# Causal grouped-query attention gated by a LoRA mixture feed-forward, with residual

A Trainium2 kernel in raw Bass, and a series of changes to it. Each change is traced through the code, then its result is given.

`project` normalises x, forms rotated q and k as three bf16 parts each, v, the LoRA inputs and the routing weights. `attend` runs 16 steps, one per batch and KV head. In each step the tensor engine issues 24 score groups, 12 value groups, 12 feed-forward products and, save in the last step, the 48 row-maximum products of the next, while scalar takes exponentials, vector the maxima, Pool the LoRA inputs and the normalised output, and sync the transfers. Most step buffers have two halves chosen by `par`, scores and maxima alternate PSUM slots, and counting semaphores, some given a starting credit, order the hand-overs between engines inside the steps. `finish` multiplies the attention output by Wo, gates it with Silu of the feed-forward output and adds x.

## The inputs

The reference program's inputs, by name, type and shape:

~~~text
L0_attn_hidden_states: float32 [2, 1024, 512]
L0_attn_Wq: float32 [512, 512]
L0_attn_Wk: float32 [128, 512]
L0_attn_Wv: float32 [128, 512]
L0_attn_Wo: float32 [512, 512]
L0_ffn_base_w: float32 [512, 512]
L0_ffn_base_b: float32 [512]
L0_ffn_A: float32 [64, 512]
L0_ffn_B: float32 [16, 512, 64]
L0_ffn_router_w: float32 [16, 512]
~~~

## The kernel

This version passes the check below.

~~~python
from contextlib import ExitStack
import numpy as np
import concourse.bass as bass
from concourse import mybir
ALU = mybir.AluOpType
ACT = mybir.ActivationFunctionType
AX_X = mybir.AxisListType.X
F32 = mybir.dt.float32
BF16 = mybir.dt.bfloat16
P = 128
BANK = 512
BATCH, SEQ, HID = 2, 1024, 512
HEADS, KV_HEADS, HEAD_DIM = 32, 8, 16
HALF = HEAD_DIM // 2
GROUP = HEADS // KV_HEADS
RANK, EXPERTS = 64, 16
TOKENS = BATCH * SEQ
TILES = TOKENS // P
KC = HID // P
CHUNK = BANK
CHUNKS = TOKENS // CHUNK
CT = CHUNK // P
QT = SEQ // P
STEPS = BATCH * KV_HEADS
ZC = EXPERTS * RANK // P
MASKED = -1.0e38
SCALE = HEAD_DIM ** -0.5
LN_EPS = 1e-5
TOP_EPS = 1e-6
LORA_SCALING = 32.0 / 64.0
QUERY_PARTS = (0, 0, 0, 1, 1, 2)
KEY_PARTS = (0, 1, 2, 0, 1, 0)
TERMS = len(QUERY_PARTS) * HEAD_DIM
SHIFT_PARTS = 2
ROWS = TERMS + SHIFT_PARTS
POSITIONS = [(c, j, max(0, P * j - BANK * c)) for c in range(SEQ // BANK) for j in range((c + 1) * BANK // P)]
NPOS = len(POSITIONS)
LAST_OF_HALF = [max(v for v, p in enumerate(POSITIONS) if p[0] == c) for c in range(2)]
FIRST_OF_HALF = [min(v for v, p in enumerate(POSITIONS) if p[0] == c) for c in range(2)]
MAX_UNITS = [(i, h, k0, min(BANK, P * (i + 1) - k0), k0 + BANK >= P * (i + 1))
             for i in range(QT) for h in range(GROUP) for k0 in range(0, P * (i + 1), BANK)]
NMAX = len(MAX_UNITS)
MAX_AT = range(2, 10)
FFN_AT = {0: [0, 1], 1: [2, 3], NPOS - 2: [4, 5, 6, 7], NPOS - 1: [8, 9, 10, 11]}
TRANSPOSE_AT = 5
def plan_tensor_engine():
    items = []
    for v, (c, j, q0) in enumerate(POSITIONS):
        stages = FFN_AT.get(v, [])
        half = len(stages) // 2
        spread = v in MAX_AT
        for pair in range(2):
            items.append((v, pair, None, 2 * (BANK - q0), spread))
            items += [(v, None, f, 4 * BANK, spread) for f in stages[half * pair:half * (pair + 1)]]
        if v:
            items.append((v - 1, None, None, 4 * (BANK - POSITIONS[v - 1][2]), spread))
    items.append((NPOS - 1, None, None, 0, False))
    columns = sum(cost for *_, cost, spread in items if spread)
    reads = [w + 64 for _, _, _, w, _ in MAX_UNITS]
    plan, m, spent = [], 0, 0
    for v, pair, stage, cost, spread in items:
        lo = m
        if spread:
            while m < NMAX and sum(reads[:m]) <= sum(reads) * spent / columns:
                m += 1
            spent += cost
        elif spent:
            m = NMAX
        plan.append((v, pair, stage, lo, m))
    return plan
P_SLOTS = 3
S_CREDIT = 2
PE_PLAN = plan_tensor_engine()
START = 1
P_CREDIT = 3
def project(nc, T, DR):
    with ExitStack() as ctx:
        def sb(name, shape, dt=F32):
            return ctx.enter_context(nc.sbuf_tensor(name, shape, dt))
        def sem(name):
            return ctx.enter_context(nc.semaphore(name))
        ps = ctx.enter_context(nc.psum_tensor("prj_ps", [P, 8, BANK], F32))
        x = sb("x", [P, 2, CT, HID])
        xnT = sb("xnT", [P, 2, KC, CHUNK])
        wq = sb("wq", [P, KC, HID])
        wk = sb("wk", [P, KC, KV_HEADS * HEAD_DIM])
        wvr = sb("wvr", [P, KC, KV_HEADS * HEAD_DIM + EXPERTS])
        wa = sb("wa", [P, KC, P])
        cos = sb("cos", [P, SEQ])
        sin = sb("sin", [P, SEQ])
        stats = sb("stats", [P, CT, 6])
        mv = sb("mv", [P, CT, 2])
        std = sb("std", [P, CT])
        rstd = sb("rstd", [P, CT])
        prod = sb("prod", [P, 4, CHUNK])
        rot = sb("rot", [P, 2, 2, CHUNK])
        parts = sb("parts", [P, 2, 3, 2, CHUNK], BF16)
        spare = T["oT"][:, :, :].rearrange("p t n -> p (t n)")
        def take(*shape):
            nonlocal spare
            n = int(np.prod(shape))
            names = "abcd"[:len(shape)]
            v = spare[:, 0:n]
            spare = spare[:, n:]
            if len(shape) > 1:
                v = v.rearrange(f"p ({' '.join(names)}) -> p {' '.join(names)}", **dict(zip(names, shape)))
            return v
        rest = take(2, 2, CHUNK)
        logit = take(TILES, EXPERTS)
        rt = take(10, TILES, EXPERTS)
        rs = take(8, TILES)
        place = take(TILES, EXPERTS)
        combT = take(2, P)
        x_in = [sem(f"x_in{i}") for i in range(2)]
        w_in = sem("w_in")
        w2_in = sem("w2_in")
        rope_in = sem("rope_in")
        masks_made = sem("masks_made")
        ln_step = sem("ln_step")
        var_ready = sem("var_ready")
        std_ready = sem("std_ready")
        xn_ready = sem("xn_ready")
        tr_done = sem("tr_done")
        xt_ready = sem("xt_ready")
        xd_out = [sem(f"xd_out{i}") for i in range(2)]
        qk_proj = sem("qk_proj")
        rope_read = sem("rope_read")
        rope_add = sem("rope_add")
        hi_ready = sem("hi_ready")
        rest_ready = sem("rest_ready")
        mid_ready = sem("mid_ready")
        low_ready = sem("low_ready")
        parts_out = [sem(f"parts_out{i}") for i in range(2)]
        va_proj = sem("va_proj")
        va_read = sem("va_read")
        rt_step = sem("rt_step")
        shifted = sem("shifted")
        expd = sem("expd")
        comb_ready = sem("comb_ready")
        comb_tr = sem("comb_tr")
        comb_copied = sem("comb_copied")
        comb_out = sem("comb_out")
        NR = 3
        block = ctx.enter_context(nc.Block())
        def rot_rows(r):
            return P if r % NR < 2 else KV_HEADS * HALF
        @block.sync
        def _(sp):
            def load_x(ck):
                if ck >= 2:
                    sp.wait_ge(tr_done, ck - 1)
                sp.dma_start(x[:, ck % 2], DR["x"][CHUNK * ck:CHUNK * (ck + 1), :].rearrange(
                    "(t p) n -> p t n", p=P)).then_inc(x_in[ck % 2], 16)
            load_x(0)
            for dst, src in ((wq, "wq"), (wk, "wk"), (wvr, "wvr"), (wa, "wa")):
                sp.dma_start(dst[:, :, :], DR[src].rearrange("(c p) n -> p c n", p=P)).then_inc(w_in, 16)
            load_x(1)
            sp.dma_start(cos[:, :], DR["cos"]).then_inc(rope_in, 16)
            sp.dma_start(sin[:, :], DR["sin"]).then_inc(rope_in, 16)
            for dst, src in ((T["base"], "base"), (T["wB"], "wB"), (T["wo"], "wo")):
                sp.dma_start(dst[:, :, :], DR[src].rearrange("(c p) n -> p c n", p=P)).then_inc(w2_in, 16)
            sp.dma_start(T["bias"][:, :], DR["bias"].to_broadcast([P, HID])).then_inc(w2_in, 16)
            for ck in range(CHUNKS):
                b, off = divmod(ck * CHUNK, SEQ)
                sp.wait_ge(xt_ready, KC * (ck + 1))
                for t in range(CT):
                    sp.dma_start(DR["xn_tiles"][CT * ck + t],
                                 xnT[:, ck % 2, :, P * t:P * (t + 1)]).then_inc(xd_out[ck % 2], 16)
                if ck + 2 < CHUNKS:
                    load_x(ck + 2)
                for k in range(NR):
                    r = NR * ck + k
                    rows = rot_rows(r)
                    for part, ready in enumerate((hi_ready, mid_ready, low_ready)):
                        sp.wait_ge(ready, r + 1)
                        for o in range(2):
                            if k < 2:
                                dst = DR["q_parts"][part, b, 16 * k:16 * k + 16, HALF * o:HALF * (o + 1),
                                                    off:off + CHUNK]
                            else:
                                dst = DR["k_parts"][b, :, part, HALF * o:HALF * (o + 1), off:off + CHUNK]
                            sp.dma_start(dst, parts[0:rows, r % 2, part, o, :]).then_inc(parts_out[r % 2], 16)
            for half in range(2):
                sp.wait_ge(comb_copied, half + 1)
                sp.dma_start(DR["combine"][half * P:(half + 1) * P, :], combT[:, half, :]).then_inc(comb_out, 16)
            sp.wait_ge(comb_out, 32)
            sp.wait_ge(w2_in, 64)
            n0, n1 = (NR * CHUNKS + 1) // 2, NR * CHUNKS // 2
            sp.wait_ge(parts_out[0], 96 * n0)
            sp.wait_ge(parts_out[1], 96 * n1)
            for i in range(2):
                sp.wait_ge(xd_out[i], 16 * CT * CHUNKS // 2)
        @block.gpsimd
        def _(pool):
            ident, identb, seen, late = T["ident"], T["identb"], T["max_mask"], T["exp_mask"]
            pool.memset(ident[:, :], 0.0).then_inc(masks_made, 1)
            pool.memset(seen[:, :], 0.0).then_inc(masks_made, 1)
            pool.memset(late[:, :], 0.0).then_inc(masks_made, 1)
            pool.memset(rt[:, 9], 0.0).then_inc(masks_made, 1)
            pool.wait_ge(masks_made, 4)
            pool.affine_select(out=ident[:, :], in_=ident[:, :], compare_op=ALU.not_equal, fill=1.0, base=0,
                               pattern=[[-1, P]], channel_multiplier=1).then_inc(masks_made, 1)
            pool.affine_select(out=seen[:, BANK - P:BANK], in_=seen[:, BANK - P:BANK], compare_op=ALU.is_ge,
                               fill=MASKED, base=0, pattern=[[-1, P]], channel_multiplier=1).then_inc(masks_made, 1)
            pool.affine_select(out=late[:, :], in_=late[:, :], compare_op=ALU.is_ge, fill=MASKED, base=0,
                               pattern=[[1, P]], channel_multiplier=-1).then_inc(masks_made, 1)
            pool.iota(place[:, :, :], pattern=[[0, TILES], [-1, EXPERTS]], base=EXPERTS, channel_multiplier=0,
                      allow_small_or_imprecise_dtypes=True).then_inc(masks_made, 1)
            pool.wait_ge(masks_made, 5)
            pool.tensor_copy(identb[:, :], ident[:, :]).then_inc(masks_made, 1)
            for r in range(NR * CHUNKS):
                rows, s = rot_rows(r), r % 2
                pool.wait_ge(hi_ready, r + 1)
                if r >= 2:
                    pool.wait_ge(low_ready, r - 1)
                pool.tensor_tensor(rest[0:rows, s], rot[0:rows, s], parts[0:rows, s, 0],
                                   ALU.subtract).then_inc(rest_ready, 1)
                pool.wait_ge(mid_ready, r + 1)
                pool.wait_ge(rest_ready, r + 1)
                pool.tensor_tensor(parts[0:rows, s, 2], rest[0:rows, s], parts[0:rows, s, 1],
                                   ALU.subtract).then_inc(low_ready, 1)
        @block.tensor
        def _(pe):
            def product(out, lhsT, rhs):
                for c in range(KC):
                    ins = pe.matmul(out, lhsT(c), rhs(c), start=(c == 0), stop=(c == KC - 1))
                return ins
            pe.wait_ge(masks_made, 9)
            for ck in range(CHUNKS):
                s = ck % 2
                if ck:
                    pe.wait_ge(va_read, 3 * ck)
                    pe.wait_ge(rope_read, NR * ck)
                for t in range(CT):
                    pe.wait_ge(xn_ready, CT * ck + t + 1)
                    for c in range(KC):
                        ins = pe.transpose(ps[:, c, P * t:P * (t + 1)], x[:, s, t, P * c:P * (c + 1)],
                                           T["ident"][:, :])
                ins.then_inc(tr_done, 1)
                if ck == 0:
                    pe.wait_ge(w_in, 64)
                pe.wait_ge(xt_ready, KC * (ck + 1))
                for k in range(2):
                    if ck:
                        pe.wait_ge(rope_read, NR * (ck - 1) + k + 1)
                    for o in range(2):
                        ins = product(ps[:, 4 + 2 * k + o, :],
                                      lambda c: wq[:, c, P * (2 * k + o):P * (2 * k + o + 1)],
                                      lambda c: xnT[:, s, c, :])
                    ins.then_inc(qk_proj, 1)
                product(ps[:, 0, :], lambda c: wk[:, c, :], lambda c: xnT[:, s, c, :]).then_inc(qk_proj, 1)
                product(ps[:, 1, :], lambda c: wa[:, c, :], lambda c: xnT[:, s, c, :]).then_inc(va_proj, 1)
                W = KV_HEADS * HEAD_DIM + EXPERTS
                for t in range(CT):
                    ins = product(ps[:, 2 + t // 2, W * (t % 2):W * (t % 2 + 1)],
                                  lambda c: xnT[:, s, c, P * t:P * (t + 1)], lambda c: wvr[:, c, :])
                    if t % 2:
                        ins.then_inc(va_proj, 1)
            pe.wait_ge(comb_ready, 1)
            pe.wait_ge(va_read, 3 * CHUNKS)
            for half in range(2):
                ins = pe.transpose(ps[:, half, 0:P],
                                   rt[:, 8, 8 * half:8 * half + 8, :].rearrange("p t e -> p (t e)"), T["ident"][:, :])
            ins.then_inc(comb_tr, 1)
        @block.scalar
        def _(act):
            def root(ck):
                act.wait_ge(var_ready, ck + 1)
                if ck:
                    act.wait_ge(xn_ready, CT * ck)
                act.activation(std[:, :], mv[:, :, 1], ACT.Sqrt).then_inc(std_ready, 1)
            root(0)
            for ck in range(CHUNKS):
                s = ck % 2
                b, off = divmod(ck * CHUNK, SEQ)
                act.wait_ge(tr_done, ck + 1)
                if ck >= 2:
                    act.wait_ge(xd_out[s], 16 * CT * (ck // 2))
                for c in range(2):
                    act.copy(xnT[:, s, c, :], ps[:, c, :]).then_inc(xt_ready, 1)
                if ck + 1 < CHUNKS:
                    root(ck + 1)
                for k in range(NR):
                    r = NR * ck + k
                    rows, q = rot_rows(r), r % 2
                    act.wait_ge(rope_add, 2 * (r + 1))
                    if r >= 2:
                        act.wait_ge(parts_out[q], 96 * (r // 2))
                    act.copy(parts[0:rows, q, 0], rot[0:rows, q]).then_inc(hi_ready, 1)
                    act.wait_ge(rest_ready, r + 1)
                    act.copy(parts[0:rows, q, 1], rest[0:rows, q]).then_inc(mid_ready, 1)
                act.wait_ge(va_proj, 3 * ck + 1)
                act.copy(T["hT"][:, CHUNK * ck:CHUNK * (ck + 1)], ps[:, 1, :]).then_inc(va_read, 1)
                W, V = KV_HEADS * HEAD_DIM + EXPERTS, KV_HEADS * HEAD_DIM
                for d in range(2):
                    act.wait_ge(va_proj, 3 * ck + 2 + d)
                    pair = ps[:, 2 + d, 0:2 * W].rearrange("p (t n) -> p t n", t=2)
                    tile = off // P + 2 * d
                    for t in range(2):
                        ins = act.copy(T["v"][:, b, :, tile + t, :],
                                       pair[:, t, 0:V].rearrange("p (g d) -> p g d", g=KV_HEADS))
                    ins = act.copy(logit[:, CT * ck + 2 * d:CT * ck + 2 * d + 2, :], pair[:, :, V:W])
                    ins.then_inc(va_read, 1)
            act.wait_ge(shifted, 1)
            act.activation(rt[:, 1], rt[:, 0], ACT.Exp).then_inc(expd, 1)
            act.wait_ge(comb_tr, 1)
            for half in range(2):
                act.copy(combT[:, half, :], ps[:, half, 0:P]).then_inc(comb_copied, 1)
        @block.vector
        def _(dve):
            ln = [0]
            def norm_chunk(ck):
                s = ck % 2
                dve.wait_ge(x_in[s], 16 * (ck // 2 + 1))
                if ck:
                    dve.wait_ge(xn_ready, CT * ck)
                for t in range(CT):
                    dve.bn_stats(stats[:, t, :], x[:, s, t, :]).then_inc(ln_step, 1)
                ln[0] += CT
                dve.wait_ge(ln_step, ln[0])
                for t in range(CT):
                    dve.bn_aggr(mv[:, t, :], stats[:, t, :]).then_inc(ln_step, 1)
                ln[0] += CT
                dve.wait_ge(ln_step, ln[0])
                dve.tensor_scalar(mv[:, :, 1], mv[:, :, 1], LN_EPS, None, ALU.add).then_inc(var_ready, 1)
                dve.wait_ge(std_ready, ck + 1)
                dve.reciprocal(rstd[:, :], std[:, :]).then_inc(ln_step, 1)
                ln[0] += 1
                dve.wait_ge(ln_step, ln[0])
                for t in range(CT):
                    dve.tensor_scalar(x[:, s, t, :], x[:, s, t, :], mv[:, t, 0:1], rstd[:, t:t + 1],
                                      ALU.subtract, ALU.mult).then_inc(xn_ready, 1)
            norm_chunk(0)
            for ck in range(CHUNKS):
                s = ck % 2
                off = ck * CHUNK % SEQ
                dve.wait_ge(tr_done, ck + 1)
                if ck >= 2:
                    dve.wait_ge(xd_out[s], 16 * CT * (ck // 2))
                for c in range(2, KC):
                    dve.tensor_copy(xnT[:, s, c, :], ps[:, c, :]).then_inc(xt_ready, 1)
                if ck + 1 < CHUNKS:
                    norm_chunk(ck + 1)
                if ck == 0:
                    dve.wait_ge(rope_in, 32)
                for k in range(NR):
                    r = NR * ck + k
                    rows, q = rot_rows(r), r % 2
                    dve.wait_ge(qk_proj, r + 1)
                    if r:
                        dve.wait_ge(rope_add, 2 * r)
                    if k < 2:
                        first, second, lo = ps[:, 4 + 2 * k, :], ps[:, 5 + 2 * k, :], 0
                    else:
                        first, second, lo = ps[0:rows, 0, :], ps[rows:2 * rows, 0, :], rows
                    ct, st = cos[0:rows, off:off + CHUNK], sin[0:rows, off:off + CHUNK]
                    ct2, st2 = cos[lo:lo + rows, off:off + CHUNK], sin[lo:lo + rows, off:off + CHUNK]
                    dve.tensor_tensor(prod[0:rows, 0], first, ct, ALU.mult)
                    dve.tensor_tensor(prod[0:rows, 1], second, st2, ALU.mult)
                    dve.tensor_tensor(prod[0:rows, 2], second, ct2, ALU.mult)
                    dve.tensor_tensor(prod[0:rows, 3], first, st, ALU.mult).then_inc(rope_read, 1)
                    dve.wait_ge(rope_read, r + 1)
                    if r >= 2:
                        dve.wait_ge(rest_ready, r - 1)
                        dve.wait_ge(hi_ready, r - 1)
                    dve.tensor_tensor(rot[0:rows, q, 0], prod[0:rows, 0], prod[0:rows, 1],
                                      ALU.subtract).then_inc(rope_add, 1)
                    dve.tensor_tensor(rot[0:rows, q, 1], prod[0:rows, 2], prod[0:rows, 3],
                                      ALU.add).then_inc(rope_add, 1)
            steps = [0]
            def link(ins):
                steps[0] += 1
                ins.then_inc(rt_step, 1)
                dve.wait_ge(rt_step, steps[0])
            def wide(a):
                return a.unsqueeze(2).to_broadcast([P, TILES, EXPERTS])
            dve.wait_ge(va_read, 3 * CHUNKS)
            link(dve.tensor_reduce(rs[:, 0], logit[:, :, :], AX_X, ALU.max))
            dve.tensor_tensor(rt[:, 0], logit[:, :, :], wide(rs[:, 0]), ALU.subtract).then_inc(shifted, 1)
            dve.wait_ge(expd, 1)
            link(dve.tensor_reduce(rs[:, 1], rt[:, 1], AX_X, ALU.add))
            link(dve.reciprocal(rs[:, 2], rs[:, 1]))
            link(dve.tensor_tensor(rt[:, 2], rt[:, 1], wide(rs[:, 2]), ALU.mult))
            dve.wait_ge(masks_made, 9)
            for best, weights in ((0, 2), (1, 4)):
                link(dve.tensor_reduce(rs[:, 3 + best], rt[:, weights], AX_X, ALU.max))
                link(dve.tensor_tensor(rt[:, 5], rt[:, weights], wide(rs[:, 3 + best]), ALU.is_equal))
                link(dve.tensor_tensor(rt[:, 5], rt[:, 5], place[:, :, :], ALU.mult))
                link(dve.tensor_reduce(rs[:, 5], rt[:, 5], AX_X, ALU.max))
                link(dve.tensor_tensor(rt[:, 6 + best], rt[:, 5], wide(rs[:, 5]), ALU.is_equal))
                if best == 0:
                    link(dve.scalar_tensor_tensor(out=rt[:, 4], in0=rt[:, 6], scalar=-2.0, in1=rt[:, 2],
                                                  op0=ALU.mult, op1=ALU.add))
            link(dve.scalar_tensor_tensor(out=rs[:, 6], in0=rs[:, 3], scalar=TOP_EPS, in1=rs[:, 4],
                                          op0=ALU.add, op1=ALU.add))
            link(dve.reciprocal(rs[:, 7], rs[:, 6]))
            link(dve.tensor_tensor(rt[:, 6], rt[:, 6], rt[:, 7], ALU.add))
            link(dve.tensor_tensor(rt[:, 6], rt[:, 6], rt[:, 2], ALU.mult))
            dve.scalar_tensor_tensor(out=rt[:, 8], in0=rt[:, 6], scalar=LORA_SCALING, in1=wide(rs[:, 7]),
                                     op0=ALU.mult, op1=ALU.mult).then_inc(comb_ready, 1)
def attend(nc, T, DR):
    with ExitStack() as ctx:
        def sb(name, shape, dt=F32):
            return ctx.enter_context(nc.sbuf_tensor(name, shape, dt))
        def sem(name):
            return ctx.enter_context(nc.semaphore(name))
        score = ctx.enter_context(nc.psum_tensor("score", [P, 2, 2, BANK], F32))
        value = ctx.enter_context(nc.psum_tensor("value", [P, BANK], F32))
        rowmax = ctx.enter_context(nc.psum_tensor("rowmax", [P, 2, BANK], F32))
        ffn = ctx.enter_context(nc.psum_tensor("ffn", [P, BANK], F32))
        q = sb("q", [P, 2, GROUP, SEQ], BF16)
        k = sb("k", [P, 2, SEQ], BF16)
        prob = sb("prob", [P, P_SLOTS, GROUP, BANK])
        vg = sb("vg", [P, 2, QT, 2 * HEAD_DIM])
        xt = sb("xt", [P, 2, KC, P])
        cb = sb("cb", [P, 2, ZC, P])
        z = sb("z", [P, 2, ZC, P])
        heads = sb("heads", [P, 2, BANK])
        raw = sb("raw", [P, SEQ])
        total = sb("total", [P, SEQ])
        inv = sb("inv", [P, SEQ])
        max_lo = sb("max_lo", [P, GROUP, QT // 2])
        max_hi = sb("max_hi", [P, GROUP, QT])
        shift = sb("shift", [GROUP * QT, SHIFT_PARTS, P], BF16)
        stack_in = [sem(f"stack_in{i}") for i in range(2)]
        stack_free = sem("stack_free")
        ones_made = sem("ones_made")
        passed = sem("passed")
        passed_sp = sem("passed_sp")
        xt_in = [sem(f"xt_in{i}") for i in range(2)]
        cb_in = [sem(f"cb_in{i}") for i in range(2)]
        shift_in = sem("shift_in")
        max_ready = sem("max_ready")
        max_read = sem("max_read")
        max_done = sem("max_done")
        max_tr = sem("max_tr")
        shift_hi = sem("shift_hi")
        shift_split = sem("shift_split")
        qk_ready = sem("qk_ready")
        exp_done = sem("exp_done")
        pv_done = sem("pv_done")
        vg_ready = sem("vg_ready")
        z_ready = sem("z_ready")
        ffn_done = sem("ffn_done")
        ffn_read = sem("ffn_read")
        heads_ready = sem("heads_ready")
        heads_in = [sem(f"heads_in{i}") for i in range(2)]
        inv_ready = sem("inv_ready")
        norm_done = sem("norm_done")
        block = ctx.enter_context(nc.Block())
        def steps(eng, body):
            with eng.Fori(0, STEPS // 2 - 1) as t:
                for par in range(2):
                    body(t, par, True, True)
            for par in range(2):
                body(STEPS // 2 - 1, par, par == 0, False)
        @block.sync
        def _(sp):
            def load_stack(g, par):
                for n, part in ((3, 0), (2, 1), (1, 2)):
                    row = QUERY_PARTS.index(part) * HEAD_DIM
                    for i in range(n):
                        sp.dma_start(q[row + 16 * i:row + 16 * i + 16, par],
                                     DR["q_parts_g"][part, bass.ds(g, 1)].rearrange("g h d s -> (g d) h s"))\
                            .then_inc(stack_in[par], 16)
                for n, row in ((3, 0), (2, 3), (1, 5)):
                    sp.dma_start(k[16 * row:16 * (row + n), par],
                                 DR["k_parts_g"][bass.ds(g, 1), 0:n].rearrange("g n d s -> (g n d) s"))\
                        .then_inc(stack_in[par], 16)
            def load_ffn(g, par):
                sp.dma_start(xt[:, par], DR["xn_tiles"][bass.ds(g, 1)].rearrange("g p c n -> (g p) c n"))\
                    .then_inc(xt_in[par], 16)
                for e in range(2):
                    src = DR["combine_t"][bass.ds(g, 1), :, e, :].to_broadcast([P // 2, ZC, P])
                    sp.dma_start(cb[P // 2 * e:P // 2 * (e + 1), par], src).then_inc(cb_in[par], 16)
            def send_shift(g, par):
                sp.wait_ge(shift_split, g + 1)
                for i in range(SHIFT_PARTS):
                    sp.dma_start(q[TERMS + i:TERMS + i + 1, par], shift[:, i, :]).then_inc(shift_in, 16)
            def send_heads(t, par, c):
                n = 2 * t + par
                sp.wait_ge(heads_ready, 2 * n + c + 1 + START)
                rows = GROUP * HEAD_DIM
                for i, dst in enumerate((raw, total)):
                    for h in range(GROUP):
                        sp.dma_start(dst[rows * par + 16 * h:rows * par + 16 * h + 16, BANK * c:BANK * (c + 1)],
                                     heads[32 * h + 16 * i:32 * h + 16 * i + 16, c, :]).then_inc(heads_in[c], 16)
            load_stack(0, 0)
            load_ffn(0, 0)
            load_stack(1, 1)
            send_shift(0, 0)
            def body(t, par, more, more2):
                n = 2 * t + par
                if more:
                    sp.wait_ge(ffn_done, n + START)
                    sp.wait_ge(z_ready, n + START)
                    sp.sem_inc(passed_sp, 1)
                    load_ffn(n + 1, 1 - par)
                sp.wait_ge(norm_done, t + START)
                send_heads(t, par, 0)
                if more:
                    send_shift(n + 1, 1 - par)
                if more2:
                    sp.wait_ge(stack_free, n + 1)
                    sp.sem_inc(passed_sp, 1)
                    load_stack(n + 2, par)
                send_heads(t, par, 1)
            steps(sp, body)
            sp.wait_ge(norm_done, STEPS // 2 + START)
        @block.tensor
        def _(pe):
            def maxima(g, lo, hi, first=False):
                par = maxima.par
                for m in range(lo, hi):
                    i, h, k0, w, _ = MAX_UNITS[m]
                    if not (first and m < 2):
                        pe.wait_ge(max_read, NMAX * g + m - 1)
                    if m == 0 and not first:
                        pe.wait_ge(shift_split, g)
                    pe.matmul(rowmax[:, m % 2, 0:w], q[0:TERMS, par, h, P * i:P * (i + 1)],
                              k[0:TERMS, par, k0:k0 + w], start=True, stop=True).then_inc(max_ready, 1)
            def transpose_maxima(g):
                pe.wait_ge(max_done, g + 1)
                pe.transpose(rowmax[0:GROUP * QT, 0, 0:P], max_hi[:, :, :].rearrange("p h i -> p (h i)"),
                             T["ident"][:, :]).then_inc(max_tr, 1)
            def values(n, par, v):
                c, j, q0 = POSITIONS[v]
                pe.wait_ge(exp_done, 2 * NPOS * n + 2 * v + 2 + S_CREDIT)
                if v == 0:
                    pe.wait_ge(vg_ready, n + 1)
                if v in FIRST_OF_HALF:
                    pe.wait_ge(heads_ready, 2 * n + c + START)
                for h in range(GROUP):
                    ins = pe.matmul(value[32 * h:32 * h + 32, q0:BANK], vg[:, par, j, :],
                                    prob[:, v % P_SLOTS, h, 0:BANK - q0],
                                    start=(v in FIRST_OF_HALF), stop=(v in LAST_OF_HALF))
                ins.then_inc(pv_done, 1)
            def feed_forward(t, par, lo, hi):
                n = 2 * t + par
                for i in range(lo, hi):
                    if i == 0:
                        pe.wait_ge(ffn_read, n + START)
                        pe.wait_ge(xt_in[par], 16 * (t + 1))
                    if i == KC:
                        pe.wait_ge(z_ready, n + 1 + START)
                    lhsT, rhs = (xt[:, par, i, :], T["base"][:, i, :]) if i < KC else \
                        (z[:, par, i - KC, :], T["wB"][:, i - KC, :])
                    ins = pe.matmul(ffn[:, :], lhsT, rhs, start=(i == 0), stop=(i == KC + ZC - 1))
                if hi == KC + ZC:
                    ins.then_inc(ffn_done, 1)
            def scores(n, par, v, pair):
                c, j, q0 = POSITIONS[v]
                u = 2 * v + pair
                pe.wait_ge(exp_done, 2 * NPOS * n + u - 1 + S_CREDIT)
                diagonal = P * j >= BANK * c
                for hh in range(2):
                    ins = pe.matmul(score[:, u % 2, hh, 0:BANK - q0], k[0:ROWS, par, P * j:P * (j + 1)],
                                    q[0:ROWS, par, 2 * pair + hh, BANK * c + q0:BANK * (c + 1)],
                                    start=True, stop=not diagonal)
                    if u == 2 * NPOS - 1 and hh == 1:
                        ins.then_inc(stack_free, 1)
                    if diagonal:
                        ins = pe.matmul(score[:, u % 2, hh, 0:P], T["identb"][:, :], T["exp_mask"][:, :],
                                        start=False, stop=True)
                ins.then_inc(qk_ready, 1)
            def body(t, par, more, more2):
                n = 2 * t + par
                pe.wait_ge(shift_in, 16 * SHIFT_PARTS * (n + 1))
                maxima.par = 1 - par
                for v, pair, stage, lo, hi in PE_PLAN:
                    if more and hi > lo:
                        if lo == 0:
                            pe.wait_ge(stack_in[1 - par], 144 * (t + par + 1))
                        maxima(n + 1, lo, hi)
                    if pair is not None:
                        scores(n, par, v, pair)
                    elif stage is not None:
                        if more and stage == TRANSPOSE_AT:
                            transpose_maxima(n + 1)
                        feed_forward(t, par, stage, stage + 1)
                    else:
                        values(n, par, v)
            maxima.par = 0
            pe.wait_ge(ones_made, 3)
            pe.wait_ge(stack_in[0], 144)
            maxima(0, 0, NMAX, first=True)
            transpose_maxima(0)
            steps(pe, body)
        @block.scalar
        def _(act):
            def copy_heads(n, c):
                act.wait_ge(pv_done, NPOS * n + LAST_OF_HALF[c] + 1 + P_CREDIT)
                act.wait_ge(heads_in[c], 128 * n + START)
                act.copy(heads[:, c, :], value[:, :]).then_inc(heads_ready, 1)
            def body(t, par, more, more2):
                n = 2 * t + par
                for v, (c, j, q0) in enumerate(POSITIONS):
                    w = BANK - q0
                    for pair in range(2):
                        u = 2 * v + pair
                        act.wait_ge(qk_ready, 2 * NPOS * n + u + 1)
                        if pair == 0:
                            act.wait_ge(pv_done, NPOS * n + v - 2 + P_CREDIT)
                        act.activation(prob[:, v % P_SLOTS, 2 * pair:2 * pair + 2, 0:w],
                                       score[:, u % 2, :, 0:w], ACT.Exp, scale=SCALE).then_inc(exp_done, 1)
                    if v == FIRST_OF_HALF[1]:
                        copy_heads(n, 0)
                copy_heads(n, 1)
            steps(act, body)
        @block.gpsimd
        def _(pool):
            pool.memset(vg[:, :, :, :], 1.0).then_inc(ones_made, 1)
            pool.wait_ge(ones_made, 1)
            pool.memset(q[TERMS:P, :, :, :], 1.0).then_inc(ones_made, 1)
            pool.wait_ge(ones_made, 2)
            pool.memset(k[TERMS:P, :, :], 1.0).then_inc(ones_made, 1)
            pool.sem_inc(exp_done, S_CREDIT)
            pool.sem_inc(pv_done, P_CREDIT)
            for s in (ffn_done, ffn_read, z_ready, heads_ready, norm_done, *heads_in):
                pool.sem_inc(s, START)
            pool.wait_ge(ones_made, 3)
            def prepare(g, par, t_in):
                pool.tensor_copy(vg[:, par, :, 0:HEAD_DIM], T["v_g"][:, bass.ds(g, 1)].rearrange(
                    "p g t d -> p (g t) d")).then_inc(vg_ready, 1)
                pool.wait_ge(cb_in[par], 32 * (t_in + 1))
                pool.tensor_tensor(z[:, par], T["hT"][:, bass.ts(g, P)].unsqueeze(1).to_broadcast([P, ZC, P]),
                                   cb[:, par], ALU.mult).then_inc(z_ready, 1)
            prepare(0, 0, 0)
            def body(t, par, more, more2):
                n = 2 * t + par
                if more:
                    pool.wait_ge(pv_done, NPOS * n + P_CREDIT)
                    pool.wait_ge(ffn_done, n + START)
                    prepare(n + 1, 1 - par, t + par)
                if par:
                    pool.wait_ge(inv_ready, t + 1)
                    pool.tensor_tensor(T["oT"][:, bass.ds(t, 1)].rearrange("p t n -> p (t n)"), raw[:, :], inv[:, :], ALU.mult).then_inc(norm_done, 1)
            steps(pool, body)
        @block.vector
        def _(dve):
            def maxima(g):
                for m, (i, h, k0, w, last) in enumerate(MAX_UNITS):
                    dve.wait_ge(max_ready, NMAX * g + m + 1)
                    if last:
                        dve.sem_inc(passed, 1)
                    s = rowmax[:, m % 2, 0:w]
                    if last:
                        ins = dve.tensor_tensor_reduce(s, s, T["max_mask"][:, BANK - w:BANK], 1.0, MASKED,
                                                       ALU.add, ALU.max, max_hi[:, h, i:i + 1])
                    else:
                        ins = dve.tensor_reduce(max_lo[:, h, i - QT // 2:i - QT // 2 + 1], s, AX_X, ALU.max)
                    ins.then_inc(max_read, 1)
                dve.wait_ge(max_read, NMAX * (g + 1))
                hi = max_hi[:, :, QT // 2:QT]
                dve.tensor_tensor(hi, hi, max_lo[:, :, :], ALU.max).then_inc(max_done, 1)
                dve.wait_ge(max_tr, g + 1)
                dve.wait_ge(shift_in, 16 * SHIFT_PARTS * g)
                m = rowmax[0:GROUP * QT, 0, 0:P]
                dve.tensor_scalar(shift[:, 0, :], m, -1.0, None, ALU.mult).then_inc(shift_hi, 1)
                dve.wait_ge(shift_hi, g + 1)
                dve.scalar_tensor_tensor(out=shift[:, 1, :], in0=m, scalar=-1.0, in1=shift[:, 0, :],
                                         op0=ALU.mult, op1=ALU.subtract).then_inc(shift_split, 1)
            def body(t, par, more, more2):
                n = 2 * t + par
                if more:
                    maxima(n + 1)
                dve.wait_ge(ffn_done, n + 1 + START)
                y = T["y"][:, bass.ds(n, 1)].rearrange("p t n -> p (t n)")
                dve.tensor_tensor(y, ffn[:, :], T["bias"][:, :], ALU.add).then_inc(ffn_read, 1)
                if par:
                    for c in range(2):
                        dve.wait_ge(heads_in[c], 128 * (n + 1) + START)
                    dve.wait_ge(norm_done, t + START)
                    dve.reciprocal(inv[:, :], total[:, :]).then_inc(inv_ready, 1)
            maxima(0)
            steps(dve, body)
def finish(nc, T, DR, out):
    NB = 4
    with ExitStack() as ctx:
        def sb(name, shape, dt=F32):
            return ctx.enter_context(nc.sbuf_tensor(name, shape, dt))
        def sem(name):
            return ctx.enter_context(nc.semaphore(name))
        ps = ctx.enter_context(nc.psum_tensor("out_ps", [P, NB, BANK], F32))
        xr = sb("xr", [P, TILES, HID])
        res = sb("res", [P, NB, HID])
        gated = sb("gated", [P, 2, HID])
        xr_in = sem("xr_in")
        attn_ready = sem("attn_ready")
        gate_ready = sem("gate_ready")
        gate_used = sem("gate_used")
        res_ready = sem("res_ready")
        res_out = [sem(f"res_out{i}") for i in range(NB)]
        block = ctx.enter_context(nc.Block())
        @block.sync
        def _(sp):
            sp.dma_start(xr[:, :, :], DR["x"].rearrange("(t p) n -> p t n", p=P)).then_inc(xr_in, 16)
            for t in range(TILES):
                sp.wait_ge(res_ready, t + 1)
                sp.dma_start(out[P * t:P * (t + 1), :], res[:, t % NB, :]).then_inc(res_out[t % NB], 16)
            for i in range(NB):
                sp.wait_ge(res_out[i], 16 * (TILES // NB))
        @block.tensor
        def _(pe):
            for t in range(TILES):
                if t >= NB:
                    pe.wait_ge(gate_used, t - NB + 1)
                b, tile = divmod(t, QT)
                for c in range(KC):
                    ins = pe.matmul(ps[:, t % NB, :], T["oT"][:, KC * b + c, P * tile:P * (tile + 1)],
                                    T["wo"][:, c, :], start=(c == 0), stop=(c == KC - 1))
                ins.then_inc(attn_ready, 1)
        @block.scalar
        def _(act):
            for t in range(TILES):
                act.activation(T["y"][:, t, :], T["y"][:, t, :], ACT.Silu).then_inc(gate_ready, 1)
        @block.vector
        def _(dve):
            dve.wait_ge(xr_in, 16)
            for t in range(TILES):
                dve.wait_ge(attn_ready, t + 1)
                dve.wait_ge(gate_ready, t + 1)
                if t >= 2:
                    dve.wait_ge(res_ready, t - 1)
                dve.tensor_tensor(gated[:, t % 2, :], ps[:, t % NB, :], T["y"][:, t, :], ALU.mult)\
                    .then_inc(gate_used, 1)
                dve.wait_ge(gate_used, t + 1)
                if t >= NB:
                    dve.wait_ge(res_out[t % NB], 16 * (t // NB))
                dve.tensor_tensor(res[:, t % NB, :], gated[:, t % 2, :], xr[:, t, :], ALU.add)\
                    .then_inc(res_ready, 1)
def build(nc, ins, out):
    DR = dict(ins)
    QSZ = [3, BATCH, HEADS, HEAD_DIM, SEQ]
    KSZ = [BATCH, KV_HEADS, 3, HEAD_DIM, SEQ]
    DR["q_parts"] = nc.dram_tensor("q_parts", QSZ, BF16, kind="Internal").ap()
    DR["k_parts"] = nc.dram_tensor("k_parts", KSZ, BF16, kind="Internal").ap()
    DR["xn_tiles"] = nc.dram_tensor("xn_tiles", [TILES, P, KC, P], F32, kind="Internal").ap()
    DR["combine"] = nc.dram_tensor("combine", [TILES * EXPERTS, P], F32, kind="Internal").ap()
    DR["q_parts_g"] = DR["q_parts"].rearrange("n b (g h) d s -> n (b g) h d s", h=GROUP)
    DR["k_parts_g"] = DR["k_parts"].rearrange("b g n d s -> (b g) n d s")
    DR["combine_t"] = DR["combine"].rearrange("(t j e) n -> t j e n", t=TILES, e=2)
    with ExitStack() as ctx:
        def sb(name, shape, dt=F32):
            return ctx.enter_context(nc.sbuf_tensor(name, shape, dt))
        T = {
            "ident": sb("ident", [P, P]),
            "identb": sb("identb", [P, P], BF16),
            "max_mask": sb("max_mask", [P, BANK]),
            "exp_mask": sb("exp_mask", [P, P], BF16),
            "base": sb("base", [P, KC, HID]),
            "wB": sb("wB", [P, ZC, HID]),
            "wo": sb("wo", [P, KC, HID]),
            "bias": sb("bias", [P, HID]),
            "v": sb("v", [P, BATCH, KV_HEADS, QT, HEAD_DIM]),
            "hT": sb("hT", [P, TOKENS]),
            "y": sb("y", [P, TILES, HID]),
            "oT": sb("oT", [P, STEPS // 2, SEQ]),
        }
        T["v_g"] = T["v"][:, :, :, :, :].rearrange("p b g t d -> p (b g) t d")
        project(nc, T, DR)
        attend(nc, T, DR)
        finish(nc, T, DR, out)
def kernel(**inputs):
    import numpy as np
    import concourse.bacc as bacc
    from concourse.bass_utils import run_bass_kernel_spmd
    x = np.asarray(inputs["L0_attn_hidden_states"])
    wq, wk, wv, wo = (np.asarray(inputs["L0_attn_" + n]) for n in ("Wq", "Wk", "Wv", "Wo"))
    base, bias, A, B, router = (np.asarray(inputs["L0_ffn_" + n]) for n in ("base_w", "base_b", "A", "B", "router_w"))
    q_rows = wq.reshape(2, HEADS // 2, 2, HALF, HID).transpose(0, 2, 1, 3, 4).reshape(HID, HID)
    k_rows = wk.reshape(KV_HEADS, 2, HALF, HID).transpose(1, 0, 2, 3).reshape(KV_HEADS * HEAD_DIM, HID)
    freq = np.float32(1.0) / np.float32(10000.0) ** (
        np.arange(0, HEAD_DIM, 2, dtype=np.float32) / np.float32(HEAD_DIM))
    angle = np.outer(np.arange(SEQ, dtype=np.float32), freq).T
    arrays = {
        "x": x.reshape(TOKENS, HID),
        "wq": q_rows.T, "wk": k_rows.T,
        "wvr": np.concatenate([wv.T, router.T], axis=1),
        "wa": np.concatenate([A.T, A.T], axis=1),
        "base": base.T,
        "wB": B.transpose(0, 2, 1).reshape(EXPERTS * RANK, HID),
        "wo": wo.T, "bias": bias.reshape(1, HID),
        "cos": np.tile(np.cos(angle), (P // HALF, 1)),
        "sin": np.tile(np.sin(angle), (P // HALF, 1)),
    }
    nc = bacc.Bacc("TRN2", target_bir_lowering=False, num_devices=1)
    feeds, ins = {}, {}
    for name, a in arrays.items():
        a = np.ascontiguousarray(a)
        feeds[f"in_{name}"] = a
        ins[name] = nc.dram_tensor(f"in_{name}", a.shape, mybir.dt.from_np(a.dtype), kind="ExternalInput").ap()
    out = nc.dram_tensor("out", (TOKENS, HID), F32, kind="ExternalOutput").ap()
    build(nc, ins, out)
    r = run_bass_kernel_spmd(nc, [feeds], core_ids=[0])
    return r.results[0]["out"].reshape(BATCH, SEQ, HID)
~~~

## The check

Each version is built for the chip and then run in the instruction-level simulator with its race detector on. The run must end, and the outputs must be finite and agree with the reference within bounds. A version can fail by a data race (a PSUM bank conflict among them), a semaphore race, a deadlock, NaN or inf, wrong values, a read of memory that it has not written, or a refusal by the build. The simulator fills memory that was never written with NaN and refuses most reads of bytes that still belong to an earlier tile.

## Change 1, to the kernel above

~~~diff
--- before.py
+++ after.py
@@ -41,32 +41,33 @@
              for i in range(QT) for h in range(GROUP) for k0 in range(0, P * (i + 1), BANK)]
 NMAX = len(MAX_UNITS)
 MAX_AT = range(2, 10)
-FFN_AT = {0: [0, 1], 1: [2, 3], NPOS - 2: [4, 5, 6, 7], NPOS - 1: [8, 9, 10, 11]}
-TRANSPOSE_AT = 5
+MAX_PER = NMAX // len(MAX_AT)
 def plan_tensor_engine():
     items = []
     for v, (c, j, q0) in enumerate(POSITIONS):
-        stages = FFN_AT.get(v, [])
-        half = len(stages) // 2
-        spread = v in MAX_AT
-        for pair in range(2):
-            items.append((v, pair, None, 2 * (BANK - q0), spread))
-            items += [(v, None, f, 4 * BANK, spread) for f in stages[half * pair:half * (pair + 1)]]
+        w = BANK - q0
+        ff = {0: range(0, 2), 1: range(2, 4), NPOS - 2: range(4, 8), NPOS - 1: range(8, 12)}.get(v, ())
+        ff = list(ff)
+        items.append((v, 0, None, 2 * w))
+        items += [(v, None, f, 4 * BANK) for f in ff[:len(ff) // 2]]
+        items.append((v, 1, None, 2 * w))
+        items += [(v, None, f, 4 * BANK) for f in ff[len(ff) // 2:]]
         if v:
-            items.append((v - 1, None, None, 4 * (BANK - POSITIONS[v - 1][2]), spread))
-    items.append((NPOS - 1, None, None, 0, False))
-    columns = sum(cost for *_, cost, spread in items if spread)
+            items.append((v - 1, None, None, 4 * (BANK - POSITIONS[v - 1][2])))
+    items.append((NPOS - 1, None, None, 0))
+    spread = [i for i, (v, pair, stage, cost) in enumerate(items) if v in MAX_AT]
+    total = sum(items[i][3] for i in spread)
     reads = [w + 64 for _, _, _, w, _ in MAX_UNITS]
     plan, m, spent = [], 0, 0
-    for v, pair, stage, cost, spread in items:
+    for i, (v, pair, stage, cost) in enumerate(items):
         lo = m
-        if spread:
-            while m < NMAX and sum(reads[:m]) <= sum(reads) * spent / columns:
+        if i in spread:
+            while m < NMAX and sum(reads[:m]) <= sum(reads) * spent / total:
                 m += 1
             spent += cost
-        elif spent:
+        elif i > spread[-1]:
             m = NMAX
-        plan.append((v, pair, stage, lo, m))
+        plan.append((v, pair, lo, m, stage, None))
     return plan
 P_SLOTS = 3
 S_CREDIT = 2
@@ -567,17 +568,17 @@
                 n = 2 * t + par
                 pe.wait_ge(shift_in, 16 * SHIFT_PARTS * (n + 1))
                 maxima.par = 1 - par
-                for v, pair, stage, lo, hi in PE_PLAN:
+                for v, pairs, lo, hi, stages, before in PE_PLAN:
                     if more and hi > lo:
                         if lo == 0:
                             pe.wait_ge(stack_in[1 - par], 144 * (t + par + 1))
                         maxima(n + 1, lo, hi)
-                    if pair is not None:
-                        scores(n, par, v, pair)
-                    elif stage is not None:
-                        if more and stage == TRANSPOSE_AT:
+                    if pairs is not None:
+                        scores(n, par, v, pairs)
+                    elif stages is not None:
+                        if v == NPOS - 2 and more and stages == KC:
                             transpose_maxima(n + 1)
-                        feed_forward(t, par, stage, stage + 1)
+                        feed_forward(t, par, stages, stages + 1)
                     else:
                         values(n, par, v)
             maxima.par = 0
~~~

The change rewrites `plan_tensor_engine`, choosing the spread items by each item's own position, reordering the plan tuples, and calling `transpose_maxima` at stage `KC` instead of stage 5. Two things are to be checked: whether all `NMAX` products of `maxima` are issued before `transpose_maxima` waits on `max_done`, and whether the entry with `lo == 0` waits on `stack_in` before any `maxima` product reads that half.

`maxima(0, 0, NMAX, first=True)` leaves `max_ready` at 48, and vector's `maxima(0)` leaves `max_done` at 1. In the new plan `spread` ends with the values item of position 9, which is appended in position 10's group, behind stages 4 to 7. The spread columns total 26624. At the values item of position 8, 23040 are spent, and 21504 * 23040 / 26624 = 18609 lies between 18048 (42 reads) and 18624 (43 reads), so `m` becomes 43. The position 10 scores and stage 4 lie outside `spread` and before `spread[-1]`, so `m` stays 43.

Stage 4 of step 0 calls `transpose_maxima(1)`, and tensor stops at `pe.wait_ge(max_done, g + 1)` for 2. Vector adds that only after unit 47. At unit 43 its `dve.wait_ge(max_ready, NMAX * g + m + 1)` wants 92, and tensor has given 48 + 43 = 91. Units 43 to 47 are issued by entries behind tensor's stopped wait.

The second place is sound: the first non-empty entry, scores (2, 0), has `lo` 0 and `hi` 1 and waits for 144, nine transfers of 16. Tensor and vector still wait on each other for ever.

Verdict: it deadlocks.

Result: the version deadlocked.

~~~text
DeadlockException: Deadlock detected!
simulate(): machine quiescent with 16 timeline(s) still parked — deadlock:
  Core 0: DVE waits for PE, PE waits for DVE.
  The program has branches, so an instruction said to be still to come may never run.
  Core 0: DVE is stuck at I-3559 (EventSemaphore, just before kernel.py:649): max_ready (Sem143) is 91 and must be >= 92. PE I-1379 (Matmult, kernel.py:521) adds 1 on each pass of its loop, and PE is stuck in that loop at I-1695; 143 more instructions would add to it.
  Core 0: PE is stuck at I-1695 (Matmult, kernel.py:525): max_done (Sem145) is 1 and must be >= 2. DVE I-3584 (TensorTensor, kernel.py:656) would add 1, but comes 16 instructions after I-3559, where DVE is stuck; 2 more instructions would add to it.
[cut]
~~~

## Change 2, to the kernel above

~~~diff
--- before.py
+++ after.py
@@ -630,7 +630,7 @@
                 n = 2 * t + par
                 if more:
                     pool.wait_ge(pv_done, NPOS * n + P_CREDIT)
-                    pool.wait_ge(ffn_done, n + START)
+                    pool.wait_ge(ffn_done, n)
                     prepare(n + 1, 1 - par, t + par)
                 if par:
                     pool.wait_ge(inv_ready, t + 1)
~~~

The change lowers the threshold of the Pool engine's `ffn_done` wait ahead of `prepare` from `n + START` to `n`. Two things are to be checked: whether the feed-forward products of step n - 1 have finished reading `z[:, 1 - par]` before `prepare` rewrites it, and whether `pv_done` reaches `NPOS * n + P_CREDIT` only after every tensor-engine instruction of step n - 1 that `prepare` must follow.

`ffn_done` starts at the credit 1 and gains 1 per step, so a threshold of `n` covers the products of steps 0 to n - 2 only. `z[:, 1 - par]` was last read in step n - 1 by stages 4 to 11 of `feed_forward`. The preceding line, `pool.wait_ge(pv_done, NPOS * n + P_CREDIT)`, still stands. In `PE_PLAN` the last entry of a step is the values item of position 11, behind stage 11. The Trainium skill, page "TensorE: Matmul & The Clock Gate", states that matmuls start and complete in program order. Completion of that last values product therefore means the reads of `z` are finished.

`pv_done` starts at 3 and gains 1 per `values` call, on the fourth of its products, so 12 per step. The count 12n + 3 needs all twelve calls of step n - 1, which also ends the reads of `vg[:, 1 - par]`. At n = 0 the count 3 is the credit alone, and half 1 has had no reader. The lowered wait removes an order that the line above it already gives.

Verdict: it passes the check.

Result: the version passed the check.

## Change 3, to the kernel above

~~~diff
--- before.py
+++ after.py
@@ -41,36 +41,9 @@
              for i in range(QT) for h in range(GROUP) for k0 in range(0, P * (i + 1), BANK)]
 NMAX = len(MAX_UNITS)
 MAX_AT = range(2, 10)
-FFN_AT = {0: [0, 1], 1: [2, 3], NPOS - 2: [4, 5, 6, 7], NPOS - 1: [8, 9, 10, 11]}
-TRANSPOSE_AT = 5
-def plan_tensor_engine():
-    items = []
-    for v, (c, j, q0) in enumerate(POSITIONS):
-        stages = FFN_AT.get(v, [])
-        half = len(stages) // 2
-        spread = v in MAX_AT
-        for pair in range(2):
-            items.append((v, pair, None, 2 * (BANK - q0), spread))
-            items += [(v, None, f, 4 * BANK, spread) for f in stages[half * pair:half * (pair + 1)]]
-        if v:
-            items.append((v - 1, None, None, 4 * (BANK - POSITIONS[v - 1][2]), spread))
-    items.append((NPOS - 1, None, None, 0, False))
-    columns = sum(cost for *_, cost, spread in items if spread)
-    reads = [w + 64 for _, _, _, w, _ in MAX_UNITS]
-    plan, m, spent = [], 0, 0
-    for v, pair, stage, cost, spread in items:
-        lo = m
-        if spread:
-            while m < NMAX and sum(reads[:m]) <= sum(reads) * spent / columns:
-                m += 1
-            spent += cost
-        elif spent:
-            m = NMAX
-        plan.append((v, pair, stage, lo, m))
-    return plan
+MAX_PER = NMAX // len(MAX_AT)
 P_SLOTS = 3
 S_CREDIT = 2
-PE_PLAN = plan_tensor_engine()
 START = 1
 P_CREDIT = 3
 def project(nc, T, DR):
@@ -506,7 +479,7 @@
                     load_stack(n + 2, par)
                 send_heads(t, par, 1)
             steps(sp, body)
-            sp.wait_ge(norm_done, STEPS // 2 + START)
+            sp.wait_ge(norm_done, STEPS // 2)
         @block.tensor
         def _(pe):
             def maxima(g, lo, hi, first=False):
@@ -548,38 +521,42 @@
                     ins = pe.matmul(ffn[:, :], lhsT, rhs, start=(i == 0), stop=(i == KC + ZC - 1))
                 if hi == KC + ZC:
                     ins.then_inc(ffn_done, 1)
-            def scores(n, par, v, pair):
-                c, j, q0 = POSITIONS[v]
-                u = 2 * v + pair
-                pe.wait_ge(exp_done, 2 * NPOS * n + u - 1 + S_CREDIT)
-                diagonal = P * j >= BANK * c
-                for hh in range(2):
-                    ins = pe.matmul(score[:, u % 2, hh, 0:BANK - q0], k[0:ROWS, par, P * j:P * (j + 1)],
-                                    q[0:ROWS, par, 2 * pair + hh, BANK * c + q0:BANK * (c + 1)],
-                                    start=True, stop=not diagonal)
-                    if u == 2 * NPOS - 1 and hh == 1:
-                        ins.then_inc(stack_free, 1)
-                    if diagonal:
-                        ins = pe.matmul(score[:, u % 2, hh, 0:P], T["identb"][:, :], T["exp_mask"][:, :],
-                                        start=False, stop=True)
-                ins.then_inc(qk_ready, 1)
             def body(t, par, more, more2):
                 n = 2 * t + par
                 pe.wait_ge(shift_in, 16 * SHIFT_PARTS * (n + 1))
                 maxima.par = 1 - par
-                for v, pair, stage, lo, hi in PE_PLAN:
-                    if more and hi > lo:
-                        if lo == 0:
-                            pe.wait_ge(stack_in[1 - par], 144 * (t + par + 1))
-                        maxima(n + 1, lo, hi)
-                    if pair is not None:
-                        scores(n, par, v, pair)
-                    elif stage is not None:
-                        if more and stage == TRANSPOSE_AT:
+                for v, (c, j, q0) in enumerate(POSITIONS):
+                    w = BANK - q0
+                    for pair in range(2):
+                        u = 2 * v + pair
+                        pe.wait_ge(exp_done, 2 * NPOS * n + u - 1 + S_CREDIT)
+                        for hh in range(2):
+                            diagonal = P * j >= BANK * c
+                            ins = pe.matmul(score[:, u % 2, hh, 0:w], k[0:ROWS, par, P * j:P * (j + 1)],
+                                            q[0:ROWS, par, 2 * pair + hh, BANK * c + q0:BANK * (c + 1)],
+                                            start=True, stop=not diagonal)
+                            if v == NPOS - 1 and u == 2 * NPOS - 1 and hh == 1:
+                                ins.then_inc(stack_free, 1)
+                            if diagonal:
+                                ins = pe.matmul(score[:, u % 2, hh, 0:P], T["identb"][:, :], T["exp_mask"][:, :],
+                                                start=False, stop=True)
+                        ins.then_inc(qk_ready, 1)
+                    if v:
+                        values(n, par, v - 1)
+                    if more and v in MAX_AT:
+                        if v == MAX_AT[0]:
+                            nxt = t + par
+                            pe.wait_ge(stack_in[1 - par], 144 * (nxt + 1))
+                        maxima(n + 1, MAX_PER * (v - MAX_AT[0]), MAX_PER * (v - MAX_AT[0] + 1))
+                    if v < 2:
+                        feed_forward(t, par, 2 * v, 2 * v + 2)
+                    if v == NPOS - 2:
+                        if more:
                             transpose_maxima(n + 1)
-                        feed_forward(t, par, stage, stage + 1)
-                    else:
-                        values(n, par, v)
+                        feed_forward(t, par, 4, 8)
+                    if v == NPOS - 1:
+                        feed_forward(t, par, 8, 12)
+                values(n, par, NPOS - 1)
             maxima.par = 0
             pe.wait_ge(ones_made, 3)
             pe.wait_ge(stack_in[0], 144)
~~~

The change replaces the computed tensor-engine plan with a fixed loop issuing `MAX_PER` maxima at each position of `MAX_AT`, and lowers sync's final `norm_done` wait by `START`. Two things are to be checked: whether the loop issues all `NMAX` maxima before `transpose_maxima` waits on `max_done`, and whether the last write to `oT` is complete before `finish` reads it.

`NMAX` is 16 units for `i` below 4 plus 32 for the rest, 48, and `MAX_AT` holds eight positions, so `MAX_PER` is 6. Position 2 issues units 0 to 5 after `pe.wait_ge(stack_in[1 - par], 144 * (nxt + 1))`, and position 9 issues 42 to 47. `transpose_maxima(n + 1)` is called at `v == NPOS - 2`, position 10. All 48 products stand ahead of it in the tensor queue, so vector can finish its 48 reads and raise `max_done` without anything from behind the wait.

`norm_done` starts at 1 and gains 1 per odd step, 9 in all. Sync's wait for 8 therefore leaves the multiply of `t` = 7 into `oT` uncovered by sync. That multiply is Pool's own instruction in the block of `attend`, and `finish` opens another `nc.Block()`. The block's end joins the engines with their compute instructions finished; the kernel leans on it already, since scalar in `finish` reads `T["y"]`, vector's output, with no wait. Tensor in `finish` starts behind that join, so it reads a complete `oT`.

Verdict: it passes the check.

Result: the version passed the check.

## Change 4, on top of change 3

~~~diff
--- before.py
+++ after.py
@@ -44,7 +44,6 @@
 MAX_PER = NMAX // len(MAX_AT)
 P_SLOTS = 3
 S_CREDIT = 2
-START = 1
 P_CREDIT = 3
 def project(nc, T, DR):
     with ExitStack() as ctx:
@@ -398,8 +397,6 @@
         stack_in = [sem(f"stack_in{i}") for i in range(2)]
         stack_free = sem("stack_free")
         ones_made = sem("ones_made")
-        passed = sem("passed")
-        passed_sp = sem("passed_sp")
         xt_in = [sem(f"xt_in{i}") for i in range(2)]
         cb_in = [sem(f"cb_in{i}") for i in range(2)]
         shift_in = sem("shift_in")
@@ -452,7 +449,7 @@
                     sp.dma_start(q[TERMS + i:TERMS + i + 1, par], shift[:, i, :]).then_inc(shift_in, 16)
             def send_heads(t, par, c):
                 n = 2 * t + par
-                sp.wait_ge(heads_ready, 2 * n + c + 1 + START)
+                sp.wait_ge(heads_ready, 2 * n + c + 1)
                 rows = GROUP * HEAD_DIM
                 for i, dst in enumerate((raw, total)):
                     for h in range(GROUP):
@@ -465,17 +462,16 @@
             def body(t, par, more, more2):
                 n = 2 * t + par
                 if more:
-                    sp.wait_ge(ffn_done, n + START)
-                    sp.wait_ge(z_ready, n + START)
-                    sp.sem_inc(passed_sp, 1)
+                    sp.wait_ge(ffn_done, n)
+                    sp.wait_ge(z_ready, n)
+                    sp.wait_ge(ones_made, 3)
                     load_ffn(n + 1, 1 - par)
-                sp.wait_ge(norm_done, t + START)
+                sp.wait_ge(norm_done, t)
                 send_heads(t, par, 0)
                 if more:
                     send_shift(n + 1, 1 - par)
                 if more2:
                     sp.wait_ge(stack_free, n + 1)
-                    sp.sem_inc(passed_sp, 1)
                     load_stack(n + 2, par)
                 send_heads(t, par, 1)
             steps(sp, body)
@@ -502,7 +498,7 @@
                 if v == 0:
                     pe.wait_ge(vg_ready, n + 1)
                 if v in FIRST_OF_HALF:
-                    pe.wait_ge(heads_ready, 2 * n + c + START)
+                    pe.wait_ge(heads_ready, 2 * n + c)
                 for h in range(GROUP):
                     ins = pe.matmul(value[32 * h:32 * h + 32, q0:BANK], vg[:, par, j, :],
                                     prob[:, v % P_SLOTS, h, 0:BANK - q0],
@@ -512,10 +508,10 @@
                 n = 2 * t + par
                 for i in range(lo, hi):
                     if i == 0:
-                        pe.wait_ge(ffn_read, n + START)
+                        pe.wait_ge(ffn_read, n)
                         pe.wait_ge(xt_in[par], 16 * (t + 1))
                     if i == KC:
-                        pe.wait_ge(z_ready, n + 1 + START)
+                        pe.wait_ge(z_ready, n + 1)
                     lhsT, rhs = (xt[:, par, i, :], T["base"][:, i, :]) if i < KC else \
                         (z[:, par, i - KC, :], T["wB"][:, i - KC, :])
                     ins = pe.matmul(ffn[:, :], lhsT, rhs, start=(i == 0), stop=(i == KC + ZC - 1))
@@ -567,7 +563,7 @@
         def _(act):
             def copy_heads(n, c):
                 act.wait_ge(pv_done, NPOS * n + LAST_OF_HALF[c] + 1 + P_CREDIT)
-                act.wait_ge(heads_in[c], 128 * n + START)
+                act.wait_ge(heads_in[c], 128 * n)
                 act.copy(heads[:, c, :], value[:, :]).then_inc(heads_ready, 1)
             def body(t, par, more, more2):
                 n = 2 * t + par
@@ -593,8 +589,6 @@
             pool.memset(k[TERMS:P, :, :], 1.0).then_inc(ones_made, 1)
             pool.sem_inc(exp_done, S_CREDIT)
             pool.sem_inc(pv_done, P_CREDIT)
-            for s in (ffn_done, ffn_read, z_ready, heads_ready, norm_done, *heads_in):
-                pool.sem_inc(s, START)
             pool.wait_ge(ones_made, 3)
             def prepare(g, par, t_in):
                 pool.tensor_copy(vg[:, par, :, 0:HEAD_DIM], T["v_g"][:, bass.ds(g, 1)].rearrange(
@@ -607,7 +601,7 @@
                 n = 2 * t + par
                 if more:
                     pool.wait_ge(pv_done, NPOS * n + P_CREDIT)
-                    pool.wait_ge(ffn_done, n + START)
+                    pool.wait_ge(ffn_done, n)
                     prepare(n + 1, 1 - par, t + par)
                 if par:
                     pool.wait_ge(inv_ready, t + 1)
@@ -619,7 +613,7 @@
                 for m, (i, h, k0, w, last) in enumerate(MAX_UNITS):
                     dve.wait_ge(max_ready, NMAX * g + m + 1)
                     if last:
-                        dve.sem_inc(passed, 1)
+                        dve.wait_ge(ones_made, 3)
                     s = rowmax[:, m % 2, 0:w]
                     if last:
                         ins = dve.tensor_tensor_reduce(s, s, T["max_mask"][:, BANK - w:BANK], 1.0, MASKED,
@@ -641,13 +635,13 @@
                 n = 2 * t + par
                 if more:
                     maxima(n + 1)
-                dve.wait_ge(ffn_done, n + 1 + START)
+                dve.wait_ge(ffn_done, n + 1)
                 y = T["y"][:, bass.ds(n, 1)].rearrange("p t n -> p (t n)")
                 dve.tensor_tensor(y, ffn[:, :], T["bias"][:, :], ALU.add).then_inc(ffn_read, 1)
                 if par:
                     for c in range(2):
-                        dve.wait_ge(heads_in[c], 128 * (n + 1) + START)
-                    dve.wait_ge(norm_done, t + START)
+                        dve.wait_ge(heads_in[c], 128 * (n + 1))
+                    dve.wait_ge(norm_done, t)
                     dve.reciprocal(inv[:, :], total[:, :]).then_inc(inv_ready, 1)
             maxima(0)
             steps(dve, body)
~~~

The change removes the `START` credit from seven semaphores and their waits, drops `passed` and `passed_sp`, and adds `ones_made` waits in sync and vector. Two things are to be checked: whether each wait without `START` still demands the same number of completed events as before, and whether first-step accesses are ordered after the Pool memsets of `vg`, `q` and `k`.

The removed loop gave 1 to each of `ffn_done`, `ffn_read`, `z_ready`, `heads_ready`, `norm_done` and the two `heads_in`, and each wait on them inside the steps loses the same 1. `pe.wait_ge(heads_ready, 2 * n + c)` still needs 2n + c completed copies. `act.wait_ge(heads_in[c], 128 * n)` still needs n full groups of eight transfers at 16 each, and 128n is a whole multiple of them. Sync's last wait keeps `STEPS // 2`: the eight multiplies now make `norm_done` exactly 8, so it covers all of them.

The memsets of `q` and `k` fill partitions 96 to 127, while `load_stack` writes 0 to 95. Tensor still runs `pe.wait_ge(ones_made, 3)` before its first product. The shift rows 96 and 97 are sent after `shift_split`, which descends from those products. Pool waits for 3 before `prepare` rewrites `vg`, and `values` waits for `vg_ready`. The added waits for 3 are met by three memsets that wait only on one another. `passed` and `passed_sp` were waited on by nobody, so dropping them unties nothing.

Verdict: it passes the check.

Result: the version passed the check.

## Change 5, on top of change 3

~~~diff
--- before.py
+++ after.py
@@ -479,7 +479,7 @@
                     load_stack(n + 2, par)
                 send_heads(t, par, 1)
             steps(sp, body)
-            sp.wait_ge(norm_done, STEPS // 2)
+            sp.wait_ge(norm_done, STEPS // 2 + START)
         @block.tensor
         def _(pe):
             def maxima(g, lo, hi, first=False):
@@ -607,7 +607,7 @@
                 n = 2 * t + par
                 if more:
                     pool.wait_ge(pv_done, NPOS * n + P_CREDIT)
-                    pool.wait_ge(ffn_done, n + START)
+                    pool.wait_ge(ffn_done, n)
                     prepare(n + 1, 1 - par, t + par)
                 if par:
                     pool.wait_ge(inv_ready, t + 1)
~~~

The change restores `START` in sync's final `norm_done` wait and lowers the Pool engine's `ffn_done` wait before `prepare` from `n + START` to `n`. Two things are to be checked: whether `norm_done` reaches exactly the count that sync's final wait demands, and whether the products of step n - 1 have finished reading `z[:, 1 - par]` before `prepare` rewrites it.

Pool adds 1 to `norm_done` in each body with `par` 1. `steps` loops `t` over 0 to 6 and then writes out `t` = 7, so there are 7 + 1 = 8 multiplies. With the credit of 1 the count ends at 9, and `sp.wait_ge(norm_done, STEPS // 2 + START)` asks for 9. It is met exactly when the last write to `oT` is complete, and it can always be reached.

`ffn_done` also carries a credit of 1, so Pool's threshold `n` covers the products of steps 0 to n - 2. `z[:, 1 - par]` is read in step n - 1 by stages 4 to 7 at position 10 and 8 to 11 at position 11. Behind them tensor issues `values(n, par, NPOS - 1)`, the twelfth `pv_done` increment of the step. The Trainium skill, page "TensorE: Matmul & The Clock Gate", has matmuls complete in program order. `pool.wait_ge(pv_done, NPOS * n + P_CREDIT)` asks for 12n + 3, which includes that last increment of step n - 1. The reads of `z` are over before `prepare` writes.

Verdict: it passes the check.

Result: the version passed the check.
